# Cross-attention block with layer norms and a top-two expert layer

A Trainium2 kernel in raw Bass, and a series of changes to it. Each change is traced through the code, then its result is given.

The kernel runs four phases, `project`, `attend`, `combine` and `experts`, each a block in which every engine has its own program and only semaphores order engines against each other. `project` normalises `x` in four groups and stores projected rows in DRAM scratch; `attend` loops over 32 batches, projects keys and values chunk by chunk in PSUM, subtracts a row maximum through an extra row of `q[0]` and `kt[1]`, and accumulates outputs and row sums in `pav`. `combine` applies the output projection, the residual, a second norm and the gate, and `experts` adds eight gated ReLU products per row tile. Matrix operands are mostly split into `hi` and `lo` parts, and most products of split operands sum three of the four cross terms. As a rule the last instruction of a producing step increments a semaphore on completion, and consumers inside the loops wait for a count computed from the loop index.

## The inputs

The reference program's inputs, by name, type and shape:

~~~text
x: float32 [32, 56, 512]
ctx_4096: float32 [32, 1500, 512]
L0_xattn_Wq: float32 [1536, 512]
L0_xattn_Wk: float32 [384, 512]
L0_xattn_Wv: float32 [384, 512]
L0_xattn_Wo: float32 [512, 1536]
L0_ffn_W_gate: float32 [512, 8]
L0_ffn_b_gate: float32 [8]
L0_ffn_W_e: float32 [8, 512, 512]
L0_ffn_b_e: float32 [8, 512]
~~~

## The kernel

This version passes the check below. Parts that the changes do not touch are left out, as marked.

~~~python
from contextlib import ExitStack
import concourse.bass as bass
from concourse import mybir
F32 = mybir.dt.float32
F32R = mybir.dt.float32r
U32 = mybir.dt.uint32
ALU = mybir.AluOpType
ACT = mybir.ActivationFunctionType
AX = mybir.AxisListType
P = 128
B, Q, D = 32, 56, 512
S = 1500
H, KV, HD = 16, 4, 96
G = H // KV
E = 8
EPS = 1e-5
SCALE = float(HD) ** -0.5
KT = D // P
ROWS = B * Q
SL = S + Q
GQ = G * Q
KD = KV * HD
HH = H * HD
PIECE = P - HD
KTILES = KD // P
CHUNKS = 3
CS = S // CHUNKS
HALVES_C = 2
KH = KT // HALVES_C
LOADS = CHUNKS * HALVES_C
RAW = 3
VT = 125
VTC = CS // VT
NVT = S // VT
GROUPS = 4
GR = ROWS // GROUPS
RT = 112
GT = GR // RT
MQ = HH // P
MK = MQ + KTILES
NOUT = MK + GT
GB = GR // Q
HALVES = 2 * KV
HALF = GQ // 2
MAXCOLS = [(0, 390), (780, 388)]
PARTS = 2 * HALVES
UNITS = 7
NU = KV * UNITS
SBANKS = 4
AHEAD = 3
PRING = 4
NPROJ = CHUNKS * KTILES + NVT
OT = ROWS // P
HT = HH // P
HEAD_PIECES = [(0, 0, 96, 0), (0, 96, 32, 1), (1, 0, 64, 1), (1, 64, 64, 2), (2, 0, 32, 2), (2, 32, 96, 3)]
def wait_apart(eng, sem, value, waited):
    eng.wait_ge(sem, value)
    eng.sem_inc(waited, 1)
def f(ap):
    return ap.bitcast(F32)
def project(nc, w, io, scratch):
    with ExitStack() as ctx:
        sb = lambda name, shape, dt=F32: ctx.enter_context(nc.sbuf_tensor(name, shape, dt))
        sem = lambda name: ctx.enter_context(nc.semaphore(name))
        wq_raw = sb("wq_raw", [P, KT, HH])
        wkv_raw = sb("wkv_raw", [P, 2, KT, KD])
        wq = [sb(f"wq_{n}", [P, KT, HH], F32R) for n in ("hi", "lo")]
        x = sb("x_group", [RT, GT, D])
        xn = sb("x_normed", [RT, GT, D])
        stats = sb("ln_stats", [RT, GT, 6])
        mv = sb("ln_mean_var", [RT, GT, 2])
        std = sb("ln_std", [RT, GT])
        rstd = sb("ln_rstd", [RT, GT])
        eps = sb("eps_p", [P, 1])
        ident = sb("ident_p", [P, P])
        xt = [sb(f"xt_{n}", [P, KT, GR], F32R) for n in ("hi", "lo")]
        out = [sb(f"proj_out_{n}", [P, 2, GR], F32R) for n in ("hi", "lo")]
        pt = [ctx.enter_context(nc.psum_tensor(f"ps_xt{i}", [P, GR], F32)) for i in range(KT)]
        po = [ctx.enter_context(nc.psum_tensor(f"ps_out{i}", [P, GR], F32)) for i in range(4)]
        waited = sem("waited_p")
        x_loaded = sem("x_loaded")
        w_loaded = [sem(f"w_loaded{i}") for i in range(3)]
        consts = sem("consts_ready")
        stats_done, mv_done, std_done, rstd_done = sem("stats_done"), sem("mv_done"), sem("std_done"), sem("rstd_done")
        normed = sem("normed")
        turned = sem("turned")
        xt_hi, xt_lo = sem("xt_hi_ready"), sem("xt_lo_ready")
        w_hi, w_lo = sem("w_hi_ready"), sem("w_lo_ready")
        out_done = sem("out_done")
        out_hi, out_lo = sem("out_hi_ready"), sem("out_lo_ready")
        stored = [sem(f"stored{i}") for i in range(2)]
        xg = io["x"].rearrange("(g t r) d -> g r t d", t=GT, r=RT)
        qk_d = [s.rearrange("(g b) m q -> g m b q", b=GB) for s in scratch["qk"]]
        v_d = [s.rearrange("(g t r) n -> g t r n", t=GT, r=RT) for s in scratch["v"]]
        def uses(i):
            return len(range(i, NOUT, 2))
        with nc.Block() as block:
            @block.sync
            def _(sp):
                sp.dma_start(x[:], xg[0]).then_inc(x_loaded, 16)
                sp.dma_start(wq_raw[:, :, 0:HH // 2], io["wq"][:, :, 0:HH // 2]).then_inc(w_loaded[0], 16)
                sp.dma_start(wq_raw[:, :, HH // 2:], io["wq"][:, :, HH // 2:]).then_inc(w_loaded[1], 16)
                sp.dma_start(wkv_raw[:, 0], io["wk"]).then_inc(w_loaded[2], 16)
                sp.dma_start(wkv_raw[:, 1], io["wv"]).then_inc(w_loaded[2], 16)
                def group(g, more):
                    if more:
                        sp.wait_ge(normed, g * GT + GT)
                        sp.dma_start(x[:], xg[g + 1]).then_inc(x_loaded, 16)
                    for n in range(NOUT):
                        sp.wait_ge(out_lo, g * NOUT + n + 1)
                        for i in range(2):
                            if n < MK:
                                src = f(out[i][:, n % 2, :]).rearrange("p (b q) -> p b q", q=Q)
                                dst = qk_d[i][g, n * P:(n + 1) * P]
                            else:
                                src, dst = f(out[i][0:RT, n % 2, 0:KD]), v_d[i][g, n - MK]
                            sp.dma_start(dst, src).then_inc(stored[n % 2], 16)
                with sp.Fori(0, GROUPS - 1) as g:
                    group(g, True)
                group(GROUPS - 1, False)
                for i in range(2):
                    sp.wait_ge(stored[i], 32 * GROUPS * uses(i))
            @block.gpsimd
            def _(pool):
                pool.memset(eps[:], EPS).then_inc(consts, 1)
                pool.memset(ident[:], 0.0).then_inc(consts, 1)
                pool.wait_ge(consts, 2)
                pool.affine_select(out=ident[:], in_=ident[:], compare_op=ALU.not_equal, fill=1.0, base=0,
                                   pattern=[[-1, P]], channel_multiplier=1).then_inc(consts, 1)
            @block.scalar
            def _(act):
                def norm_scale(g):
                    act.wait_ge(mv_done, g * GT + GT)
                    act.activation(std[:], mv[:, :, 1], ACT.Sqrt, bias=eps[0:RT]).then_inc(std_done, 1)
                def split_out(g, n):
                    act.wait_ge(out_done, g * NOUT + n + 1)
                    act.wait_ge(stored[n % 2], g * (32 * uses(n % 2)) + 32 * (n // 2))
                    R, N = (P, GR) if n < MK else (RT, KD)
# ... lines 139 to 163 left out
                with act.Fori(0, GROUPS - 1) as g:
                    group(g, True)
                group(GROUPS - 1, False)
            @block.vector
            def _(dve):
                def moments(g):
                    dve.wait_ge(x_loaded, g * 16 + 16)
                    for t in range(GT):
                        dve.bn_stats(stats[:, t, :], x[:, t, :]).then_inc(stats_done, 1)
                    for t in range(GT):
                        wait_apart(dve, stats_done, g * GT + t + 1, waited)
                        dve.bn_aggr(mv[:, t, :], stats[:, t, :]).then_inc(mv_done, 1)
                def norm(g):
                    dve.wait_ge(std_done, g + 1)
                    dve.wait_ge(turned, g * KT)
                    dve.reciprocal(rstd[:], std[:]).then_inc(rstd_done, 1)
                    dve.wait_ge(rstd_done, g + 1)
                    for t in range(GT):
                        dve.tensor_scalar(xn[:, t, :], x[:, t, :], mv[:, t, 0:1], rstd[:, t:t + 1],
                                          ALU.subtract, ALU.mult).then_inc(normed, 1)
                def split_out(g, n):
                    dve.wait_ge(out_hi, g * NOUT + n + 1)
                    R, N = (P, GR) if n < MK else (RT, KD)
# ... lines 187 to 216 left out
            def _(pe):
                pe.wait_ge(consts, 3)
                def turn(g):
                    pe.wait_ge(normed, g * GT + GT)
                    pe.wait_ge(xt_lo, g * KT)
                    for k in range(KT):
                        for t in range(GT):
                            mm = pe.transpose(pt[k][:, t * RT:(t + 1) * RT], xn[:, t, k * P:(k + 1) * P], ident[0:RT, 0:RT])
                        mm.then_inc(turned, 1)
                def product(g, n):
                    if n < 4:
# ... lines 228 to 231 left out
                    for j in range(3 * KT):
# ... lines 233 to 236 left out
                        else:
                            t = n - MK
                            mm = pe.matmul(po[n % 4][0:RT, 0:KD], xt[a][:, k, t * RT:(t + 1) * RT], w["wv"][b][:, k, :],
                                           start=(j == 0), stop=(j == last))
                    mm.then_inc(out_done, 1)
                def group(g):
                    turn(g)
# ... lines 244 to 251 left out
def attend(nc, w, io, scratch):
    with ExitStack() as ctx:
        sb = lambda name, shape, dt=F32: ctx.enter_context(nc.sbuf_tensor(name, shape, dt))
        sem = lambda name: ctx.enter_context(nc.semaphore(name))
        raw = sb("ctx_raw", [P, RAW, KH, CS])
        ct = [sb(f"ctx_{n}", [P, CHUNKS, KT, CS], F32R) for n in ("hi", "lo")]
        kt = [sb("keys_hi", [HD, KV, SL], F32R), sb("keys_lo", [HD + 1, KV, SL], F32R)]
        vt_hi = sb("values_hi", [VT, NVT + 1, KV, HD + 1], F32R)
        vt_lo = sb("values_lo", [VT, NVT + 1, KV, HD], F32R)
        q = [sb("queries_hi", [HD + 1, KV * GQ], F32R), sb("queries_lo", [HD, KV * GQ], F32R)]
        pr = sb("probs", [VT, 2, 2 * GQ])
        prs = [sb(f"probs_{n}", [VT, PRING, 2 * GQ], F32R) for n in ("hi", "lo")]
        mpart = sb("max_parts", [HALF, HALVES, 2])
        mrow = sb("max_rows", [HALF, HALVES])
        mdiag = prs[1][0:HALF, 0:2, 0:KV * HALF]
        negident = sb("neg_ident", [HALF, HALF])
        ones = sb("ones_a", [HALF, P], F32R)
        osb = sb("attended", [HD + 1, 2, GQ])
        pproj = [ctx.enter_context(nc.psum_tensor(f"ps_proj{i}", [P, 512], F32)) for i in range(2)]
        psc = ctx.enter_context(nc.psum_tensor("ps_scores", [P, SBANKS, 512], F32))
        pav = ctx.enter_context(nc.psum_tensor("ps_attended", [P, 2, 512], F32))
        ctx_loaded = [sem(f"ctx_loaded{i}") for i in range(RAW)]
        qk_loaded, v_loaded = sem("qk_loaded"), sem("v_loaded")
        cleared = sem("ident_cleared")
        consts = sem("consts_ready_a")
        ctx_hi, ctx_lo = sem("ctx_hi_ready"), sem("ctx_lo_ready")
        proj_done = sem("proj_done")
        proj_hi, proj_lo = sem("proj_hi_ready"), sem("proj_lo_ready")
        maxmm_done, max_done = sem("max_scores_done"), sem("max_done")
        mrow_done, mdiag_done, mb_done, mneg_done = sem("max_rows_done"), sem("max_diag_done"), sem("max_spread"), sem("max_in_queries")
        scores_done, exp_done, p_hi, p_lo = sem("scores_done"), sem("exp_done"), sem("p_hi_ready"), sem("p_lo_ready")
        pv_done = sem("pv_done")
        o_copied, z_done = sem("o_copied"), sem("z_inverted")
# ... lines 285 to 288 left out
        with nc.Block() as block:
            @block.sync
            def _(sp):
                def load_qk(b):
                    for i in range(2):
                        sp.dma_start(f(q[i][0:HD, :]).rearrange("d (h q) -> d h q", q=Q),
                                     qk_d[i][b, 0:HH].rearrange("(h d) q -> d h q", d=HD)).then_inc(qk_loaded, 16)
                        rows = qk_d[i][b, HH:HH + KD].rearrange("(i r) q -> i r q", r=P)
                        sp.dma_start(f(kt[i][0:HD, 0:KTILES, S:SL]),
                                     rows[:, 0:HD].rearrange("i r q -> r i q")).then_inc(qk_loaded, 16)
                        for j in range(KTILES):
                            sp.dma_start(f(kt[i][j * PIECE:(j + 1) * PIECE, KTILES, S:SL]),
                                         rows[j, HD:P]).then_inc(qk_loaded, 16)
                def load_v(b):
# ... lines 303 to 327 left out
                    sp.wait_ge(scores_done, b * NU + NU)
                    load_qk(b + 1)
                    sp.wait_ge(pv_done, b * NU + NU)
                    load_v(b + 1)
                store(B - 1)
                for i in range(2):
                    sp.wait_ge(stored[i], B * KV // 2 * 32)
            @block.gpsimd
            def _(pool):
                pool.memset(negident[:], 0.0).then_inc(cleared, 1)
                pool.wait_ge(cleared, 1)
                pool.affine_select(out=negident[:], in_=negident[:], compare_op=ALU.not_equal, fill=-1.0, base=0,
                                   pattern=[[-1, HALF]], channel_multiplier=1).then_inc(consts, 1)
                def split_lo(b, n):
                    pool.wait_ge(ctx_hi, b * LOADS + n + 1)
                    c, k = n // HALVES_C, n % HALVES_C * KH
                    pool.tensor_tensor(ct[1][:, c, k:k + KH], raw[:, n % RAW], f(ct[0][:, c, k:k + KH]),
                                       ALU.subtract).then_inc(ctx_lo, 1)
                with pool.Fori(0, B) as b:
                    for n in range(LOADS):
                        split_lo(b, n)
            @block.scalar
            def _(act):
# ... lines 351 to 355 left out
                def keys(b, c, i):
                    s = slice(c * CS, (c + 1) * CS)
                    n = c * KTILES + i
                    act.wait_ge(proj_done, b * NPROJ + n + 1)
                    act.copy(kt[0][0:HD, i, s], pproj[n % 2][0:HD, 0:CS])
                    act.copy(kt[0][i * PIECE:(i + 1) * PIECE, KTILES, s], pproj[n % 2][HD:P, 0:CS]).then_inc(proj_hi, 1)
                def values(b, t):
                    n = CHUNKS * KTILES + t
                    act.wait_ge(proj_done, b * NPROJ + n + 1)
                    act.copy(vt_hi[:, t, :, 0:HD], pproj[n % 2][0:VT, 0:KD].rearrange("p (h d) -> p h d", d=HD)).then_inc(proj_hi, 1)
                def exp(b, u):
                    j = u % UNITS
                    R, N = (VT, 2 * GQ) if j < UNITS - 1 else (Q, GQ)
# ... lines 369 to 371 left out
                def probs_hi(b, u):
                    j = u % UNITS
                    R, N = (VT, 2 * GQ) if j < UNITS - 1 else (Q, GQ)
# ... lines 375 to 377 left out
                def take_out(b, h):
                    act.wait_ge(pv_done, b * NU + (h + 1) * UNITS)
                    act.wait_ge(stored[h % 2], b * 64 + 32 * (h // 2))
                    act.copy(osb[0:HD, h % 2, :], pav[0:HD, h % 2, 0:GQ]).then_inc(o_copied, 1)
                def batch(b, more):
                    for c in range(CHUNKS):
                        for i in range(KTILES):
                            keys(b, c, i)
                    for t in range(NVT):
                        values(b, t)
                        if more and t in (4, 8):
                            act.wait_ge(proj_done, b * NPROJ + CHUNKS * KTILES + t)
                            split_ctx(b + 1, t // VTC - 1)
                    act.wait_ge(mb_done, b + 1)
                    act.copy(q[0][HD:HD + 1, :], pav[HD:HD + 1, :, 0:KV * HALF]).then_inc(mneg_done, 1)
                    for u in range(NU + 1):
                        if u < NU:
# ... lines 395 to 402 left out
                    take_out(b, KV - 1)
                for c in range(CHUNKS):
                    split_ctx(0, c)
                with act.Fori(0, B - 1) as b:
                    batch(b, True)
                batch(B - 1, False)
            @block.vector
            def _(dve):
                dve.memset(f(ones[:]), 1.0).then_inc(consts, 1)
                dve.memset(f(vt_hi[:, :, :, HD:HD + 1]), 1.0).then_inc(consts, 1)
                dve.memset(f(kt[1][HD:HD + 1]), 1.0).then_inc(consts, 1)
                dve.wait_ge(consts, 4)
                def keys(b, c, i):
                    s = slice(c * CS, (c + 1) * CS)
                    n = c * KTILES + i
                    dve.wait_ge(proj_hi, b * NPROJ + n + 1)
                    dve.tensor_tensor(kt[1][0:HD, i, s], pproj[n % 2][0:HD, 0:CS], f(kt[0][0:HD, i, s]), ALU.subtract)
                    piece = slice(i * PIECE, (i + 1) * PIECE)
                    dve.tensor_tensor(kt[1][piece, KTILES, s], pproj[n % 2][HD:P, 0:CS], f(kt[0][piece, KTILES, s]),
                                      ALU.subtract).then_inc(proj_lo, 1)
                def values(b, t):
                    n = CHUNKS * KTILES + t
                    dve.wait_ge(proj_hi, b * NPROJ + n + 1)
                    dve.tensor_tensor(vt_lo[:, t], pproj[n % 2][0:VT, 0:KD].rearrange("p (h d) -> p h d", d=HD),
                                      f(vt_hi[:, t, :, 0:HD]), ALU.subtract).then_inc(proj_lo, 1)
                def part_max(b, p):
                    dve.wait_ge(maxmm_done, b * PARTS + p + 1)
                    N = MAXCOLS[p % 2][1]
                    k = 2 * (p % 2)
                    dve.tensor_reduce(mpart[:, p // 2, p % 2:p % 2 + 1], psc[0:HALF, k:k + 2, 0:N], AX.XY, ALU.max).then_inc(max_done, 1)
                def row_max(b):
# ... lines 434 to 436 left out
                    for i in range(2):
                        shape = [HALF, KV, HALF]
                        dve.tensor_tensor(mdiag[:, i, :].rearrange("p (a b) -> p a b", a=KV),
                                          negident[:].unsqueeze(1).broadcast_to(shape),
                                          mrow[:, i * KV:(i + 1) * KV].unsqueeze(2).broadcast_to(shape),
                                          ALU.mult).then_inc(mdiag_done, 1)
                def probs_lo(b, u):
                    j = u % UNITS
                    R, N = (VT, 2 * GQ) if j < UNITS - 1 else (Q, GQ)
# ... lines 446 to 448 left out
                def invert(b, h):
                    dve.wait_ge(pv_done, b * NU + (h + 1) * UNITS)
                    dve.wait_ge(stored[h % 2], b * 64 + 32 * (h // 2))
                    dve.reciprocal(osb[HD:HD + 1, h % 2, :], pav[HD:HD + 1, h % 2, 0:GQ]).then_inc(z_done, 1)
                with dve.Fori(0, B) as b:
                    for c in range(CHUNKS):
                        for i in range(KTILES):
                            keys(b, c, i)
                    for t in range(NVT):
                        values(b, t)
                        for p in (2 * t, 2 * t + 1):
# ... lines 460 to 462 left out
                            row_max(b)
                    for u in range(NU):
                        probs_lo(b, u)
                        if u >= 9 and (u - 9) % UNITS == AHEAD - 2:
                            invert(b, (u - 9) // UNITS)
                    invert(b, KV - 1)
            @block.tensor
            def _(pe):
                TERMS = ((0, 0), (0, 1), (1, 0))
                pe.wait_ge(consts, 4)
                def project_keys(b, c, i):
                    n = c * KTILES + i
                    if i == 0:
                        pe.wait_ge(ctx_lo, b * LOADS + (c + 1) * HALVES_C)
                    pe.wait_ge(proj_lo, b * NPROJ + max(n - 1, 0))
                    for j in range(3 * KT):
                        a, v = TERMS[j % 3]
                        mm = pe.matmul(pproj[n % 2][:, 0:CS], w["wk"][a][:, j // 3, i * P:(i + 1) * P], ct[v][:, c, j // 3, :],
                                       start=(j == 0), stop=(j == 3 * KT - 1))
                    mm.then_inc(proj_done, 1)
                def project_values(b, t):
                    n = CHUNKS * KTILES + t
                    pe.wait_ge(proj_lo, b * NPROJ + n - 1)
                    s = slice(t % VTC * VT, (t % VTC + 1) * VT)
                    for j in range(3 * KT):
                        a, v = TERMS[j % 3]
                        mm = pe.matmul(pproj[n % 2][0:VT, 0:KD], ct[a][:, t // VTC, j // 3, s], w["wv"][v][:, j // 3, :],
                                       start=(j == 0), stop=(j == 3 * KT - 1))
                    mm.then_inc(proj_done, 1)
                def max_scores(b, p):
                    if p == 0:
# ... lines 494 to 498 left out
                    for i in range(2):
                        mm = pe.matmul(psc[0:HALF, 2 * (p % 2) + i, 0:N], q[0][0:HD, h * HALF:(h + 1) * HALF],
                                       kt[0][:, h // 2, first + i * N:first + (i + 1) * N], start=True, stop=True)
                    mm.then_inc(maxmm_done, 1)
                def spread_max(b):
                    pe.wait_ge(mdiag_done, 2 * b + 2)
                    pe.wait_ge(o_copied, b * KV)
                    pe.wait_ge(z_done, b * KV)
                    for i in range(2):
                        mm = pe.matmul(pav[:, i, 0:KV * HALF], ones[:], mdiag[:, i, :], start=True, stop=True)
                    mm.then_inc(mb_done, 1)
                def scores(b, u):
                    h, j = u // UNITS, u % UNITS
# ... lines 512 to 518 left out
                    for n, t in enumerate(tiles):
                        s = slice(t * VT, min((t + 1) * VT, SL))
                        R = s.stop - s.start
                        o = psc[0:R, u % SBANKS, n * GQ:(n + 1) * GQ]
                        c = slice(h * GQ, (h + 1) * GQ)
                        pe.matmul(o, kt[1][:, h, s], q[0][:, c], start=True, stop=False)
                        pe.matmul(o, kt[0][:, h, s], q[1][:, c], start=False, stop=False)
                        mm = pe.matmul(o, kt[0][:, h, s], q[0][0:HD, c], start=False, stop=True)
                    mm.then_inc(scores_done, 1)
                def weigh(b, u):
                    h, j = u // UNITS, u % UNITS
# ... lines 530 to 533 left out
                    if j == 0 and h >= 2:
                        pe.wait_ge(o_copied, b * KV + h - 1)
                        pe.wait_ge(z_done, b * KV + h - 1)
                    tiles = (2 * j, 2 * j + 1) if j < UNITS - 1 else (NVT,)
                    for n, t in enumerate(tiles):
                        R = VT if t < NVT else Q
                        c = slice(n * GQ, (n + 1) * GQ)
                        o = pav[0:HD + 1, h % 2, 0:GQ]
                        hi, lo = (x[0:R, u % PRING, c] for x in prs)
                        pe.matmul(o, vt_hi[0:R, t, h], hi, start=(t == 0), stop=False)
                        pe.matmul(pav[0:HD, h % 2, 0:GQ], vt_lo[0:R, t, h], hi, start=False, stop=False)
                        mm = pe.matmul(o, vt_hi[0:R, t, h], lo, start=False, stop=(t == NVT))
                    mm.then_inc(pv_done, 1)
                with pe.Fori(0, B) as b:
                    for c in range(CHUNKS):
                        for i in range(KTILES):
                            project_keys(b, c, i)
                    for t in range(NVT):
                        project_values(b, t)
                        for p in (2 * t, 2 * t + 1):
                            if p < PARTS:
                                max_scores(b, p)
                        if t == NVT - 2:
                            spread_max(b)
                    for u in range(AHEAD):
# ... lines 559 to 563 left out
def combine(nc, io, scratch):
    with ExitStack() as ctx:
        sb = lambda name, shape, dt=F32: ctx.enter_context(nc.sbuf_tensor(name, shape, dt))
        sem = lambda name: ctx.enter_context(nc.semaphore(name))
        wo_raw = sb("wo_raw", [P, HT, D])
        wo = [sb(f"wo_{n}", [P, HT, D], F32R) for n in ("hi", "lo")]
        wg = sb("w_gate", [P, KT, E])
        bg = sb("b_gate", [1, E])
# ... lines 572 to 578 left out
        an = sb("att_scaled", [P, HT, P])
        ats = [sb(f"att_{n}", [P, HT, P], F32R) for n in ("hi", "lo")]
        x = sb("x_rows", [P, 2, D])
        x1 = sb("x1", [P, 2, D + E])
# ... lines 583 to 588 left out
        sel = sb("selected", [P, E])
        po = [ctx.enter_context(nc.psum_tensor(f"ps_o{i}", [P, D], F32)) for i in range(2)]
        pt = ctx.enter_context(nc.psum_tensor("ps_t", [P, KT, P], F32))
        pg = ctx.enter_context(nc.psum_tensor("ps_g", [P, E], F32))
        loaded = [sem(f"rows_loaded{i}") for i in range(2)]
        w_loaded, small_loaded, consts = sem("wo_loaded"), sem("small_loaded"), sem("consts_g")
        w_hi, w_lo = sem("wo_hi_ready"), sem("wo_lo_ready")
        scaled, a_hi, a_lo = sem("att_scaled_done"), sem("att_hi_ready"), sem("att_lo_ready")
        o_done, x1_done = sem("o_done"), sem("x1_done")
        waited = sem("waited_g")
        chain, std_done, normed = sem("dve_chain"), sem("std_done_g"), sem("normed_g")
        turned, xt_done, g_done, gate_done = sem("turned_g"), sem("xt_ready"), sem("gate_logits"), sem("gate_done")
        stored = [sem(f"rows_stored{i}") for i in range(2)]
        att_v = scratch["att"].rearrange("(k p) r -> p k r", p=P)
        x_v = io["x"].rearrange("(t r) d -> t r d", r=P)
        CHAIN = 9
        ROW_LOADS = 16 * (2 + len(HEAD_PIECES))
        with nc.Block() as block:
            @block.sync
            def _(sp):
                def load(t, s):
                    cols = bass.ds(t * P, P)
                    sp.dma_start(att[:, s], att_v[:, :, cols]).then_inc(loaded[s], 16)
                    sp.dma_start(x[:, s], x_v[t]).then_inc(loaded[s], 16)
                    for k, p0, n, h in HEAD_PIECES:
                        src = scratch["rz"][:, cols].rearrange("(a h) r -> h a r", h=4)[h:h + 1]
                        sp.dma_start(rz[p0:p0 + n, s].rearrange("p (a k) r -> p a k r", k=3)[:, :, k, :],
                                     src.broadcast_to([n, HT // 3, P])).then_inc(loaded[s], 16)
                def store(t, s):
                    sp.wait_ge(gate_done, t + 1)
                    sp.dma_start(scratch["x1"][t], x1[:, s]).then_inc(stored[s], 16)
                    sp.wait_ge(xt_done, t + 1)
                    sp.dma_start(scratch["xt"][t], xt[:, s]).then_inc(stored[s], 16)
                load(0, 0)
                sp.dma_start(wo_raw[:], io["wo"]).then_inc(w_loaded, 16)
                sp.dma_start(wg[:], io["wg"]).then_inc(small_loaded, 16)
                sp.dma_start(bg[:], io["bg"]).then_inc(small_loaded, 16)
                load(1, 1)
                def tile(t, s, more):
                    if more:
                        sp.wait_ge(x1_done, t + 1)
                        load(t + 2, s)
                    store(t, s)
                with sp.Fori(0, OT // 2 - 1) as i:
                    for s in range(2):
                        tile(2 * i + s, s, True)
                for s in range(2):
                    tile(OT - 2 + s, s, False)
                for s in range(2):
                    sp.wait_ge(stored[s], 32 * OT // 2)
            @block.gpsimd
            def _(pool):
                pool.memset(eps[:], EPS).then_inc(consts, 1)
                pool.memset(ones[:], 1.0).then_inc(consts, 1)
                pool.memset(ident[:], 0.0).then_inc(consts, 1)
                pool.iota(iota_u[:], pattern=[[1, E]], base=0, channel_multiplier=0).then_inc(consts, 1)
                pool.wait_ge(consts, 4)
                pool.affine_select(out=ident[:], in_=ident[:], compare_op=ALU.not_equal, fill=1.0, base=0,
                                   pattern=[[-1, P]], channel_multiplier=1).then_inc(consts, 1)
                pool.tensor_copy(iota[:], iota_u[:]).then_inc(consts, 1)
            @block.scalar
            def _(act):
                act.wait_ge(consts, 6)
                act.wait_ge(w_loaded, 16)
                for k in range(3):
                    third = slice(k * HT // 3, (k + 1) * HT // 3)
                    act.copy(wo[0][:, third], wo_raw[:, third]).then_inc(w_hi, 1)
                def split(t):
                    act.wait_ge(scaled, t + 1)
                    act.wait_ge(o_done, t)
                    act.copy(ats[0][:], an[:]).then_inc(a_hi, 1)
                def spread(t):
                    act.wait_ge(chain, t * CHAIN + 2)
                    act.activation(std[:], mv[:, 1:2], ACT.Sqrt, bias=eps[:]).then_inc(std_done, 1)
                with act.Fori(0, OT // 2) as i:
                    for s in range(2):
                        t = 2 * i + s
                        split(t)
                        spread(t)
                        act.wait_ge(turned, t + 1)
                        act.wait_ge(stored[s], 32 * i)
                        act.copy(xt[:, s], pt[:]).then_inc(xt_done, 1)
            @block.vector
            def _(dve):
                dve.wait_ge(consts, 6)
                for k in range(3):
                    dve.wait_ge(w_hi, k + 1)
                    third = slice(k * HT // 3, (k + 1) * HT // 3)
                    dve.tensor_tensor(wo[1][:, third], wo_raw[:, third], f(wo[0][:, third]), ALU.subtract).then_inc(w_lo, 1)
                def scale(t, i, s):
                    dve.wait_ge(loaded[s], i * ROW_LOADS + ROW_LOADS)
                    dve.wait_ge(a_lo, t)
                    dve.tensor_tensor(an[:], att[:, s], rz[:, s], ALU.mult).then_inc(scaled, 1)
                with dve.Fori(0, OT // 2) as i:
                    for s in range(2):
                        t = 2 * i + s
                        at = lambda k: t * CHAIN + k
                        scale(t, i, s)
                        dve.wait_ge(a_hi, t + 1)
                        dve.tensor_tensor(ats[1][:], an[:], f(ats[0][:]), ALU.subtract).then_inc(a_lo, 1)
                        dve.wait_ge(o_done, t + 1)
                        dve.wait_ge(stored[s], 32 * i)
                        dve.tensor_tensor(x1[:, s, 0:D], po[s][:], x[:, s], ALU.add).then_inc(x1_done, 1)
                        dve.wait_ge(x1_done, t + 1)
                        dve.bn_stats(stats[:], x1[:, s, 0:D]).then_inc(chain, 1)
                        wait_apart(dve, chain, at(1), waited)
                        dve.bn_aggr(mv[:], stats[:]).then_inc(chain, 1)
                        dve.wait_ge(std_done, t + 1)
                        dve.reciprocal(rstd[:], std[:]).then_inc(chain, 1)
                        dve.wait_ge(chain, at(3))
                        dve.wait_ge(turned, t)
                        dve.tensor_scalar(xn[:], x1[:, s, 0:D], mv[:, 0:1], rstd[:], ALU.subtract, ALU.mult).then_inc(normed, 1)
                        dve.wait_ge(g_done, t + 1)
                        dve.tensor_copy(lg[:], pg[:]).then_inc(chain, 1)
                        wait_apart(dve, chain, at(4), waited)
                        dve.max(top[:], lg[:]).then_inc(chain, 1)
                        wait_apart(dve, chain, at(5), waited)
                        dve.max_index(topi[:], top[:], lg[:]).then_inc(chain, 1)
                        dve.wait_ge(chain, at(6))
                        dve.tensor_copy(topf[:], topi[:]).then_inc(chain, 1)
                        dve.wait_ge(chain, at(7))
                        dve.tensor_scalar(sel[:], iota[:], topf[:, 0:1], 0.5, ALU.is_equal, ALU.mult).then_inc(chain, 1)
                        dve.tensor_scalar(lg[:], iota[:], topf[:, 1:2], 0.5, ALU.is_equal, ALU.mult).then_inc(chain, 1)
                        dve.wait_ge(chain, at(9))
                        dve.tensor_tensor(x1[:, s, D:D + E], sel[:], lg[:], ALU.add).then_inc(gate_done, 1)
            @block.tensor
            def _(pe):
                pe.wait_ge(consts, 6)
                pe.wait_ge(small_loaded, 32)
                with pe.Fori(0, OT // 2) as i:
                    for s in range(2):
                        t = 2 * i + s
                        pe.wait_ge(a_lo, t + 1)
                        pe.wait_ge(w_lo, 3)
                        n = 3 * HT
                        for j in range(n):
                            a, v = ((0, 0), (0, 1), (1, 0))[j % 3]
                            mm = pe.matmul(po[s][:], ats[a][:, j // 3, :], wo[v][:, j // 3, :], start=(j == 0), stop=(j == n - 1))
                        mm.then_inc(o_done, 1)
                        pe.wait_ge(normed, t + 1)
                        for k in range(KT):
                            mm = pe.transpose(pt[:, k, :], xn[:, k * P:(k + 1) * P], ident[:])
                        mm.then_inc(turned, 1)
                        pe.wait_ge(xt_done, t + 1)
                        for k in range(KT):
                            pe.matmul(pg[:], xt[:, s, k, :], wg[:, k, :], start=(k == 0), stop=False)
                        pe.matmul(pg[:], ones[:], bg[:], start=False, stop=True).then_inc(g_done, 1)
def experts(nc, io, scratch, out_d):
    with ExitStack() as ctx:
        sb = lambda name, shape, dt=F32: ctx.enter_context(nc.sbuf_tensor(name, shape, dt))
        sem = lambda name: ctx.enter_context(nc.semaphore(name))
        BANKS, YRING = 4, 2
# ... lines 741 to 752 left out
        po = [ctx.enter_context(nc.psum_tensor(f"ps_e{i}", [P, D], F32)) for i in range(BANKS)]
# ... lines 754 to 762 left out
        with nc.Block() as block:
            @block.sync
            def _(sp):
                def load(t, s):
                    sp.dma_start(xt[:, s], scratch["xt"][t]).then_inc(loaded[s], 16)
                    sp.dma_start(x1[:, s], scratch["x1"][t]).then_inc(loaded[s], 16)
                load(0, 0)
                sp.dma_start(be_raw[:], io["be"]).then_inc(b_loaded, 16)
                for e in range(E):
                    if e >= 2:
                        sp.wait_ge(w_lo, e - 1)
                    sp.dma_start(we_raw[:, e % 2], io["we"][:, e]).then_inc(w_loaded[e % 2], 16)
                    if e == 1:
                        load(1, 1)
                        sp.wait_ge(b_lo, 1)
                        sp.dma_start(f(be[E:2 * E, :]), f(be_lo[:])).then_inc(b_moved, 16)
                def tile(t, s, more):
                    sp.wait_ge(acc_done, t * E + E)
                    if more:
                        load(t + 2, s)
                    sp.dma_start(out_v[t], acc[:, s]).then_inc(stored[s], 16)
                with sp.Fori(0, OT // 2 - 1) as i:
                    for s in range(2):
                        tile(2 * i + s, s, True)
                for s in range(2):
                    tile(OT - 2 + s, s, False)
                for s in range(2):
                    sp.wait_ge(stored[s], 16 * OT // 2)
            @block.gpsimd
            def _(pool):
                pool.memset(pick_f[:], 0.0).then_inc(consts, 1)
                for n in range(2):
                    pool.wait_ge(consts, n + 1)
                    pool.affine_select(out=pick_f[:], in_=pick_f[:], compare_op=ALU.not_equal, fill=1.0, base=-E * n,
                                       pattern=[[-1, E], [0, P]], channel_multiplier=1).then_inc(consts, 1)
            @block.scalar
            def _(act):
                def split(t, i, s):
                    act.wait_ge(loaded[s], i * 32 + 32)
                    act.copy(xs[0][:, s], xt[:, s]).then_inc(x_hi, 1)
                split(0, 0, 0)
                act.wait_ge(b_loaded, 16)
                act.copy(be[0:E, :], be_raw[:]).then_inc(b_hi, 1)
                for e in range(E):
                    act.wait_ge(w_loaded[e % 2], 16 * (e // 2) + 16)
                    act.copy(we[0][:, e], we_raw[:, e % 2]).then_inc(w_hi, 1)
                def tile(i, s, more):
                    t = 2 * i + s
                    for e in range(E):
                        act.wait_ge(e_done, t * E + e + 1)
                        act.wait_ge(acc_done, t * E + max(e - 1, 0))
                        act.activation(y[:, e % YRING], po[e % BANKS][:], ACT.Relu, scale=x1[:, s, D + e:D + e + 1]).then_inc(relu_done, 1)
                        if e == 2 and more:
                            split(t + 1, i + s, 1 - s)
                with act.Fori(0, OT // 2 - 1) as i:
                    for s in range(2):
                        tile(i, s, True)
                for s in range(2):
                    tile(OT // 2 - 1, s, s == 0)
            @block.vector
            def _(dve):
                def split(t, s):
                    dve.wait_ge(x_hi, t + 1)
                    dve.tensor_tensor(xs[1][:, s], xt[:, s], f(xs[0][:, s]), ALU.subtract).then_inc(x_lo, 1)
                split(0, 0)
                dve.wait_ge(b_hi, 1)
                dve.tensor_tensor(be_lo[:], be_raw[:], f(be[0:E, :]), ALU.subtract).then_inc(b_lo, 1)
                dve.wait_ge(consts, 3)
                dve.tensor_copy(pick[:], pick_f[:]).then_inc(consts, 1)
                for e in range(E):
                    dve.wait_ge(w_hi, e + 1)
                    dve.tensor_tensor(we[1][:, e], we_raw[:, e % 2], f(we[0][:, e]), ALU.subtract).then_inc(w_lo, 1)
                def tile(i, s, more):
                    t = 2 * i + s
                    dve.wait_ge(stored[s], 16 * i)
                    for e in range(E):
                        dve.wait_ge(relu_done, t * E + e + 1)
                        dve.wait_ge(acc_done, t * E + e)
                        dve.tensor_tensor(acc[:, s], x1[:, s, 0:D] if e == 0 else acc[:, s], y[:, e % YRING], ALU.add).then_inc(acc_done, 1)
                        if e == 2 and more:
                            split(t + 1, 1 - s)
                with dve.Fori(0, OT // 2 - 1) as i:
                    for s in range(2):
                        tile(i, s, True)
                for s in range(2):
                    tile(OT // 2 - 1, s, s == 0)
            @block.tensor
            def _(pe):
                pe.wait_ge(consts, 4)
                pe.wait_ge(b_moved, 16)
                with pe.Fori(0, OT // 2) as i:
                    for s in range(2):
                        t = 2 * i + s
                        pe.wait_ge(x_lo, t + 1)
                        for e in range(E):
                            pe.wait_ge(w_lo, e + 1)
                            pe.wait_ge(relu_done, t * E + max(e - BANKS + 1, 0))
                            for j in range(3 * KT):
                                a, v = ((0, 0), (0, 1), (1, 0))[j % 3]
                                pe.matmul(po[e % BANKS][:], xs[a][:, s, j // 3, :], we[v][:, e, j // 3, :], start=(j == 0), stop=False)
                            pe.matmul(po[e % BANKS][:], pick[:, e, :], be[:], start=False, stop=True).then_inc(e_done, 1)
def build(nc, io, out_d):
    scratch = {
        "qk": [nc.dram_tensor(f"qk_{n}", (B, HH + KD, Q), F32, kind="Internal").ap() for n in ("hi", "lo")],
        "v": [nc.dram_tensor(f"v_{n}", (ROWS, KD), F32, kind="Internal").ap() for n in ("hi", "lo")],
        "att": nc.dram_tensor("att_t", (HH, ROWS), F32, kind="Internal").ap(),
        "rz": nc.dram_tensor("rz", (H, ROWS), F32, kind="Internal").ap(),
        "x1": nc.dram_tensor("x1_gate", (OT, P, D + E), F32, kind="Internal").ap(),
        "xt": nc.dram_tensor("xt_normed", (OT, P, KT * P), F32, kind="Internal").ap(),
    }
    scratch["xt"] = scratch["xt"].rearrange("t p (k r) -> t p k r", k=KT)
    with ExitStack() as ctx:
        w = {name: [ctx.enter_context(nc.sbuf_tensor(f"{name}_{n}", [P, KT, KD], F32R)) for n in ("hi", "lo")]
# ... lines 876 to 880 left out
def kernel(x, ctx_4096, L0_xattn_Wq, L0_xattn_Wk, L0_xattn_Wv, L0_xattn_Wo, L0_ffn_W_gate, L0_ffn_b_gate,
# ... lines 882 to 905 left out
    io = {k: nc.dram_tensor(f"in_{k}", v.shape, F32, kind="ExternalInput").ap() for k, v in arrays.items()}
    out_d = nc.dram_tensor("out", (ROWS, D), F32, kind="ExternalOutput").ap()
# ... lines 908 to 911 left out
~~~

## The check

Each version is built for the chip and then run in the instruction-level simulator with its race detector on. The run must end, and the outputs must be finite and agree with the reference within bounds. A version can fail by a data race (a PSUM bank conflict among them), a semaphore race, a deadlock, NaN or inf, wrong values, a read of memory that it has not written, or a refusal by the build. The simulator fills memory that was never written with NaN and refuses most reads of bytes that still belong to an earlier tile.

## Change 1, to the kernel above

~~~diff
--- before.py
+++ after.py
@@ -53,9 +53,6 @@
 OT = ROWS // P
 HT = HH // P
 HEAD_PIECES = [(0, 0, 96, 0), (0, 96, 32, 1), (1, 0, 64, 1), (1, 64, 64, 2), (2, 0, 32, 2), (2, 32, 96, 3)]
-def wait_apart(eng, sem, value, waited):
-    eng.wait_ge(sem, value)
-    eng.sem_inc(waited, 1)
 def f(ap):
     return ap.bitcast(F32)
 def project(nc, w, io, scratch):
@@ -77,7 +74,6 @@
         out = [sb(f"proj_out_{n}", [P, 2, GR], F32R) for n in ("hi", "lo")]
         pt = [ctx.enter_context(nc.psum_tensor(f"ps_xt{i}", [P, GR], F32)) for i in range(KT)]
         po = [ctx.enter_context(nc.psum_tensor(f"ps_out{i}", [P, GR], F32)) for i in range(4)]
-        waited = sem("waited_p")
         x_loaded = sem("x_loaded")
         w_loaded = [sem(f"w_loaded{i}") for i in range(3)]
         consts = sem("consts_ready")
@@ -171,7 +167,7 @@
                     for t in range(GT):
                         dve.bn_stats(stats[:, t, :], x[:, t, :]).then_inc(stats_done, 1)
                     for t in range(GT):
-                        wait_apart(dve, stats_done, g * GT + t + 1, waited)
+                        dve.wait_ge(stats_done, g * GT + t + 1)
                         dve.bn_aggr(mv[:, t, :], stats[:, t, :]).then_inc(mv_done, 1)
                 def norm(g):
                     dve.wait_ge(std_done, g + 1)
@@ -272,7 +268,6 @@
         pav = ctx.enter_context(nc.psum_tensor("ps_attended", [P, 2, 512], F32))
         ctx_loaded = [sem(f"ctx_loaded{i}") for i in range(RAW)]
         qk_loaded, v_loaded = sem("qk_loaded"), sem("v_loaded")
-        cleared = sem("ident_cleared")
         consts = sem("consts_ready_a")
         ctx_hi, ctx_lo = sem("ctx_hi_ready"), sem("ctx_lo_ready")
         proj_done = sem("proj_done")
@@ -334,8 +329,8 @@
                     sp.wait_ge(stored[i], B * KV // 2 * 32)
             @block.gpsimd
             def _(pool):
-                pool.memset(negident[:], 0.0).then_inc(cleared, 1)
-                pool.wait_ge(cleared, 1)
+                pool.memset(negident[:], 0.0).then_inc(consts, 1)
+                pool.wait_ge(consts, 1)
                 pool.affine_select(out=negident[:], in_=negident[:], compare_op=ALU.not_equal, fill=-1.0, base=0,
                                    pattern=[[-1, HALF]], channel_multiplier=1).then_inc(consts, 1)
                 def split_lo(b, n):
@@ -411,7 +406,7 @@
                 dve.memset(f(ones[:]), 1.0).then_inc(consts, 1)
                 dve.memset(f(vt_hi[:, :, :, HD:HD + 1]), 1.0).then_inc(consts, 1)
                 dve.memset(f(kt[1][HD:HD + 1]), 1.0).then_inc(consts, 1)
-                dve.wait_ge(consts, 4)
+                dve.wait_ge(consts, 5)
                 def keys(b, c, i):
                     s = slice(c * CS, (c + 1) * CS)
                     n = c * KTILES + i
@@ -469,7 +464,7 @@
             @block.tensor
             def _(pe):
                 TERMS = ((0, 0), (0, 1), (1, 0))
-                pe.wait_ge(consts, 4)
+                pe.wait_ge(consts, 5)
                 def project_keys(b, c, i):
                     n = c * KTILES + i
                     if i == 0:
@@ -541,8 +536,8 @@
                         o = pav[0:HD + 1, h % 2, 0:GQ]
                         hi, lo = (x[0:R, u % PRING, c] for x in prs)
                         pe.matmul(o, vt_hi[0:R, t, h], hi, start=(t == 0), stop=False)
-                        pe.matmul(pav[0:HD, h % 2, 0:GQ], vt_lo[0:R, t, h], hi, start=False, stop=False)
-                        mm = pe.matmul(o, vt_hi[0:R, t, h], lo, start=False, stop=(t == NVT))
+                        pe.matmul(o, vt_hi[0:R, t, h], lo, start=False, stop=False)
+                        mm = pe.matmul(pav[0:HD, h % 2, 0:GQ], vt_lo[0:R, t, h], hi, start=False, stop=(t == NVT))
                     mm.then_inc(pv_done, 1)
                 with pe.Fori(0, B) as b:
                     for c in range(CHUNKS):
@@ -595,7 +590,6 @@
         w_hi, w_lo = sem("wo_hi_ready"), sem("wo_lo_ready")
         scaled, a_hi, a_lo = sem("att_scaled_done"), sem("att_hi_ready"), sem("att_lo_ready")
         o_done, x1_done = sem("o_done"), sem("x1_done")
-        waited = sem("waited_g")
         chain, std_done, normed = sem("dve_chain"), sem("std_done_g"), sem("normed_g")
         turned, xt_done, g_done, gate_done = sem("turned_g"), sem("xt_ready"), sem("gate_logits"), sem("gate_done")
         stored = [sem(f"rows_stored{i}") for i in range(2)]
@@ -691,7 +685,7 @@
                         dve.tensor_tensor(x1[:, s, 0:D], po[s][:], x[:, s], ALU.add).then_inc(x1_done, 1)
                         dve.wait_ge(x1_done, t + 1)
                         dve.bn_stats(stats[:], x1[:, s, 0:D]).then_inc(chain, 1)
-                        wait_apart(dve, chain, at(1), waited)
+                        dve.wait_ge(chain, at(1))
                         dve.bn_aggr(mv[:], stats[:]).then_inc(chain, 1)
                         dve.wait_ge(std_done, t + 1)
                         dve.reciprocal(rstd[:], std[:]).then_inc(chain, 1)
@@ -700,9 +694,9 @@
                         dve.tensor_scalar(xn[:], x1[:, s, 0:D], mv[:, 0:1], rstd[:], ALU.subtract, ALU.mult).then_inc(normed, 1)
                         dve.wait_ge(g_done, t + 1)
                         dve.tensor_copy(lg[:], pg[:]).then_inc(chain, 1)
-                        wait_apart(dve, chain, at(4), waited)
+                        dve.wait_ge(chain, at(4))
                         dve.max(top[:], lg[:]).then_inc(chain, 1)
-                        wait_apart(dve, chain, at(5), waited)
+                        dve.wait_ge(chain, at(5))
                         dve.max_index(topi[:], top[:], lg[:]).then_inc(chain, 1)
                         dve.wait_ge(chain, at(6))
                         dve.tensor_copy(topf[:], topi[:]).then_inc(chain, 1)
~~~

The change drops `wait_apart` for plain waits, counts the `negident` memset on `consts` instead of `cleared` with thresholds raised to five, and reorders the matmuls in `weigh`. Two things are to be checked: whether `pool.wait_ge(consts, 1)` can be met only by the memset of `negident`, and whether every row of `pav` is fully accumulated when `pv_done` is incremented.

In `attend`, `consts` now has five adders of one each: `pool.memset(negident[:], 0.0)`, the `pool.affine_select` on `negident`, and the vector engine's memsets of `ones`, `vt_hi` and `kt[1]`. The three vector memsets stand behind no wait in their block, so the one of `ones` can finish while `negident` is still being zeroed, and it takes `consts` from 0 to 1. Then `pool.wait_ge(consts, 1)` passes on another engine's increment. The Trainium skill's page "GPSIMD Engine Reference" says that completion gates only what waits on the semaphore and does not hold back the next Pool instruction. The in-place `affine_select` is therefore not ordered after the zeros: a semaphore race.

In `weigh`, row `HD` takes its last term from the `vt_hi` by `lo` matmul, one ahead of the matmul that carries `pv_done`. The skill's page "PSUM — Partial Sum Buffer" has matmuls complete in program order, so every row of `pav` is accumulated. The waits for 5 need all five adders, and the plain waits keep their values. The race at `negident` breaks the version.

Verdict: it fails with a semaphore race.

Result: the version failed with a semaphore race.

~~~text
SemaphoreRace: Pool (I-1302) waits for semaphore $125 consts_ready_a >= 1, which can be met by Pool (I-1298) (incremented it to 1) and also by DVE (I-1954) (incremented it to 2), DVE (I-1955) (incremented it to 3), DVE (I-1956) (incremented it to 4): on hardware the wait may pass after either.
~~~

## Change 2, to the kernel above

~~~diff
--- before.py
+++ after.py
@@ -272,7 +272,6 @@
         pav = ctx.enter_context(nc.psum_tensor("ps_attended", [P, 2, 512], F32))
         ctx_loaded = [sem(f"ctx_loaded{i}") for i in range(RAW)]
         qk_loaded, v_loaded = sem("qk_loaded"), sem("v_loaded")
-        cleared = sem("ident_cleared")
         consts = sem("consts_ready_a")
         ctx_hi, ctx_lo = sem("ctx_hi_ready"), sem("ctx_lo_ready")
         proj_done = sem("proj_done")
@@ -334,8 +333,8 @@
                     sp.wait_ge(stored[i], B * KV // 2 * 32)
             @block.gpsimd
             def _(pool):
-                pool.memset(negident[:], 0.0).then_inc(cleared, 1)
-                pool.wait_ge(cleared, 1)
+                pool.memset(negident[:], 0.0).then_inc(consts, 1)
+                pool.wait_ge(consts, 1)
                 pool.affine_select(out=negident[:], in_=negident[:], compare_op=ALU.not_equal, fill=-1.0, base=0,
                                    pattern=[[-1, HALF]], channel_multiplier=1).then_inc(consts, 1)
                 def split_lo(b, n):
@@ -411,7 +410,7 @@
                 dve.memset(f(ones[:]), 1.0).then_inc(consts, 1)
                 dve.memset(f(vt_hi[:, :, :, HD:HD + 1]), 1.0).then_inc(consts, 1)
                 dve.memset(f(kt[1][HD:HD + 1]), 1.0).then_inc(consts, 1)
-                dve.wait_ge(consts, 4)
+                dve.wait_ge(consts, 5)
                 def keys(b, c, i):
                     s = slice(c * CS, (c + 1) * CS)
                     n = c * KTILES + i
@@ -469,7 +468,7 @@
             @block.tensor
             def _(pe):
                 TERMS = ((0, 0), (0, 1), (1, 0))
-                pe.wait_ge(consts, 4)
+                pe.wait_ge(consts, 5)
                 def project_keys(b, c, i):
                     n = c * KTILES + i
                     if i == 0:
@@ -541,8 +540,8 @@
                         o = pav[0:HD + 1, h % 2, 0:GQ]
                         hi, lo = (x[0:R, u % PRING, c] for x in prs)
                         pe.matmul(o, vt_hi[0:R, t, h], hi, start=(t == 0), stop=False)
-                        pe.matmul(pav[0:HD, h % 2, 0:GQ], vt_lo[0:R, t, h], hi, start=False, stop=False)
-                        mm = pe.matmul(o, vt_hi[0:R, t, h], lo, start=False, stop=(t == NVT))
+                        pe.matmul(o, vt_hi[0:R, t, h], lo, start=False, stop=False)
+                        mm = pe.matmul(pav[0:HD, h % 2, 0:GQ], vt_lo[0:R, t, h], hi, start=False, stop=(t == NVT))
                     mm.then_inc(pv_done, 1)
                 with pe.Fori(0, B) as b:
                     for c in range(CHUNKS):
~~~

The change counts the memset of `negident` on `consts` instead of `cleared`, raises two waits to five, and swaps the last two matmuls in `weigh`. Two things are to be checked: whether row `HD` of `pav` is complete though the closing matmul writes rows `0:HD`, and whether `affine_select` on `negident` starts only after its memset, whichever engine increments `consts` first.

`o` is `pav[0:HD + 1, h % 2, 0:GQ]`, 97 rows, and both `vt_hi` matmuls of a tile write it, while the `vt_lo` matmul writes rows 0 to 95. After the swap, row 96 takes its last term from the `lo` matmul of tile `NVT`, one ahead of the matmul with `stop=(t == NVT)`, whose completion increments `pv_done`. Matmuls complete in program order, so that increment covers row 96 too. `start=(t == 0)` stays on the first matmul.

`negident` is zeroed by `pool.memset(negident[:], 0.0)`, which now adds 1 to `consts`. The vector engine's memsets of `ones`, `vt_hi` and `kt[1]` add 1 each to the same semaphore, with no wait in front of them. If `ones` is done first, `consts` is 1 while the zeros are still being written, and `pool.wait_ge(consts, 1)` passes. Issue order on the Pool queue does not make `affine_select` wait for the memset to complete, so this wait was the whole ordering. It can be met by the wrong adder, which is a semaphore race.

Verdict: it fails with a semaphore race.

Result: the version failed with a semaphore race.

~~~text
SemaphoreRace: Pool (I-1310) waits for semaphore $126 consts_ready_a >= 1, which can be met by Pool (I-1306) (incremented it to 1) and also by DVE (I-1962) (incremented it to 2), DVE (I-1963) (incremented it to 3), DVE (I-1964) (incremented it to 4): on hardware the wait may pass after either.
~~~

## Change 3, to the kernel above

This one passes the check and is taken as given; a later change starts from it.

~~~diff
--- before.py
+++ after.py
@@ -77,7 +77,6 @@
         out = [sb(f"proj_out_{n}", [P, 2, GR], F32R) for n in ("hi", "lo")]
         pt = [ctx.enter_context(nc.psum_tensor(f"ps_xt{i}", [P, GR], F32)) for i in range(KT)]
         po = [ctx.enter_context(nc.psum_tensor(f"ps_out{i}", [P, GR], F32)) for i in range(4)]
-        waited = sem("waited_p")
         x_loaded = sem("x_loaded")
         w_loaded = [sem(f"w_loaded{i}") for i in range(3)]
         consts = sem("consts_ready")
@@ -171,7 +170,7 @@
                     for t in range(GT):
                         dve.bn_stats(stats[:, t, :], x[:, t, :]).then_inc(stats_done, 1)
                     for t in range(GT):
-                        wait_apart(dve, stats_done, g * GT + t + 1, waited)
+                        dve.wait_ge(stats_done, g * GT + t + 1)
                         dve.bn_aggr(mv[:, t, :], stats[:, t, :]).then_inc(mv_done, 1)
                 def norm(g):
                     dve.wait_ge(std_done, g + 1)
~~~

## Change 4, on top of change 3

~~~diff
--- before.py
+++ after.py
@@ -50,6 +50,7 @@
 AHEAD = 3
 PRING = 4
 NPROJ = CHUNKS * KTILES + NVT
+NHI = 2 * CHUNKS * KTILES + NVT
 OT = ROWS // P
 HT = HH // P
 HEAD_PIECES = [(0, 0, 96, 0), (0, 96, 32, 1), (1, 0, 64, 1), (1, 64, 64, 2), (2, 0, 32, 2), (2, 32, 96, 3)]
@@ -77,6 +78,7 @@
         out = [sb(f"proj_out_{n}", [P, 2, GR], F32R) for n in ("hi", "lo")]
         pt = [ctx.enter_context(nc.psum_tensor(f"ps_xt{i}", [P, GR], F32)) for i in range(KT)]
         po = [ctx.enter_context(nc.psum_tensor(f"ps_out{i}", [P, GR], F32)) for i in range(4)]
+        waited = sem("waited_p")
         x_loaded = sem("x_loaded")
         w_loaded = [sem(f"w_loaded{i}") for i in range(3)]
         consts = sem("consts_ready")
@@ -271,7 +273,6 @@
         pav = ctx.enter_context(nc.psum_tensor("ps_attended", [P, 2, 512], F32))
         ctx_loaded = [sem(f"ctx_loaded{i}") for i in range(RAW)]
         qk_loaded, v_loaded = sem("qk_loaded"), sem("v_loaded")
-        cleared = sem("ident_cleared")
         consts = sem("consts_ready_a")
         ctx_hi, ctx_lo = sem("ctx_hi_ready"), sem("ctx_lo_ready")
         proj_done = sem("proj_done")
@@ -333,8 +334,8 @@
                     sp.wait_ge(stored[i], B * KV // 2 * 32)
             @block.gpsimd
             def _(pool):
-                pool.memset(negident[:], 0.0).then_inc(cleared, 1)
-                pool.wait_ge(cleared, 1)
+                pool.memset(negident[:], 0.0).then_inc(consts, 1)
+                pool.wait_ge(consts, 1)
                 pool.affine_select(out=negident[:], in_=negident[:], compare_op=ALU.not_equal, fill=-1.0, base=0,
                                    pattern=[[-1, HALF]], channel_multiplier=1).then_inc(consts, 1)
                 def split_lo(b, n):
@@ -410,7 +411,7 @@
                 dve.memset(f(ones[:]), 1.0).then_inc(consts, 1)
                 dve.memset(f(vt_hi[:, :, :, HD:HD + 1]), 1.0).then_inc(consts, 1)
                 dve.memset(f(kt[1][HD:HD + 1]), 1.0).then_inc(consts, 1)
-                dve.wait_ge(consts, 4)
+                dve.wait_ge(consts, 5)
                 def keys(b, c, i):
                     s = slice(c * CS, (c + 1) * CS)
                     n = c * KTILES + i
@@ -468,7 +469,7 @@
             @block.tensor
             def _(pe):
                 TERMS = ((0, 0), (0, 1), (1, 0))
-                pe.wait_ge(consts, 4)
+                pe.wait_ge(consts, 5)
                 def project_keys(b, c, i):
                     n = c * KTILES + i
                     if i == 0:
@@ -540,8 +541,8 @@
                         o = pav[0:HD + 1, h % 2, 0:GQ]
                         hi, lo = (x[0:R, u % PRING, c] for x in prs)
                         pe.matmul(o, vt_hi[0:R, t, h], hi, start=(t == 0), stop=False)
-                        pe.matmul(pav[0:HD, h % 2, 0:GQ], vt_lo[0:R, t, h], hi, start=False, stop=False)
-                        mm = pe.matmul(o, vt_hi[0:R, t, h], lo, start=False, stop=(t == NVT))
+                        pe.matmul(o, vt_hi[0:R, t, h], lo, start=False, stop=False)
+                        mm = pe.matmul(pav[0:HD, h % 2, 0:GQ], vt_lo[0:R, t, h], hi, start=False, stop=(t == NVT))
                     mm.then_inc(pv_done, 1)
                 with pe.Fori(0, B) as b:
                     for c in range(CHUNKS):
@@ -594,7 +595,6 @@
         w_hi, w_lo = sem("wo_hi_ready"), sem("wo_lo_ready")
         scaled, a_hi, a_lo = sem("att_scaled_done"), sem("att_hi_ready"), sem("att_lo_ready")
         o_done, x1_done = sem("o_done"), sem("x1_done")
-        waited = sem("waited_g")
         chain, std_done, normed = sem("dve_chain"), sem("std_done_g"), sem("normed_g")
         turned, xt_done, g_done, gate_done = sem("turned_g"), sem("xt_ready"), sem("gate_logits"), sem("gate_done")
         stored = [sem(f"rows_stored{i}") for i in range(2)]
@@ -690,7 +690,7 @@
                         dve.tensor_tensor(x1[:, s, 0:D], po[s][:], x[:, s], ALU.add).then_inc(x1_done, 1)
                         dve.wait_ge(x1_done, t + 1)
                         dve.bn_stats(stats[:], x1[:, s, 0:D]).then_inc(chain, 1)
-                        wait_apart(dve, chain, at(1), waited)
+                        dve.wait_ge(chain, at(1))
                         dve.bn_aggr(mv[:], stats[:]).then_inc(chain, 1)
                         dve.wait_ge(std_done, t + 1)
                         dve.reciprocal(rstd[:], std[:]).then_inc(chain, 1)
@@ -699,9 +699,9 @@
                         dve.tensor_scalar(xn[:], x1[:, s, 0:D], mv[:, 0:1], rstd[:], ALU.subtract, ALU.mult).then_inc(normed, 1)
                         dve.wait_ge(g_done, t + 1)
                         dve.tensor_copy(lg[:], pg[:]).then_inc(chain, 1)
-                        wait_apart(dve, chain, at(4), waited)
+                        dve.wait_ge(chain, at(4))
                         dve.max(top[:], lg[:]).then_inc(chain, 1)
-                        wait_apart(dve, chain, at(5), waited)
+                        dve.wait_ge(chain, at(5))
                         dve.max_index(topi[:], top[:], lg[:]).then_inc(chain, 1)
                         dve.wait_ge(chain, at(6))
                         dve.tensor_copy(topf[:], topi[:]).then_inc(chain, 1)
~~~

The change moves the `negident` memset's count from `cleared` to `consts` with thresholds of five, reorders matmuls in `weigh`, uses plain waits in `combine`, and declares `NHI` and `waited_p`. Two things are to be checked: whether a value of one on `consts` proves to the `pool` queue that `negident` is cleared, and whether the waits on `chain` alone order `bn_aggr`, `max` and `max_index`.

`consts` in `attend` is now raised by the Pool memset of `negident`, by `affine_select`, and by three vector memsets, of `ones`, `vt_hi` and `kt[1]`: five adders of 1. The Pool memset and the vector memsets begin on separate engines with no wait between them. Suppose `ones` finishes first: `consts` is 1, `pool.wait_ge(consts, 1)` passes, and the zeros of `negident` need not have landed. A Pool instruction is not held back until the one before it completes, so `affine_select`, which reads `negident` in place, has lost its only ordering. A value of one proves that some memset is done, not which. This is a semaphore race.

On `chain`, tile t adds 9, and the wait at(9) near its end collects them all. Before `bn_aggr`, `max` and `max_index` exactly 1, 4 and 5 increments of the tile have been issued, and the waits ask for at(1), at(4) and at(5), so these three are ordered. `NHI` and the `waited_p` semaphore order nothing. The wait on `consts` is what fails.

Verdict: it fails with a semaphore race.

Result: the version failed with a semaphore race.

~~~text
SemaphoreRace: Pool (I-1302) waits for semaphore $126 consts_ready_a >= 1, which can be met by Pool (I-1298) (incremented it to 1) and also by DVE (I-1954) (incremented it to 2), DVE (I-1955) (incremented it to 3), DVE (I-1956) (incremented it to 4): on hardware the wait may pass after either.
~~~

## Change 5, to the kernel above

~~~diff
--- before.py
+++ after.py
@@ -691,7 +691,7 @@
                         dve.tensor_tensor(x1[:, s, 0:D], po[s][:], x[:, s], ALU.add).then_inc(x1_done, 1)
                         dve.wait_ge(x1_done, t + 1)
                         dve.bn_stats(stats[:], x1[:, s, 0:D]).then_inc(chain, 1)
-                        wait_apart(dve, chain, at(1), waited)
+                        dve.wait_ge(chain, at(1))
                         dve.bn_aggr(mv[:], stats[:]).then_inc(chain, 1)
                         dve.wait_ge(std_done, t + 1)
                         dve.reciprocal(rstd[:], std[:]).then_inc(chain, 1)
@@ -700,9 +700,9 @@
                         dve.tensor_scalar(xn[:], x1[:, s, 0:D], mv[:, 0:1], rstd[:], ALU.subtract, ALU.mult).then_inc(normed, 1)
                         dve.wait_ge(g_done, t + 1)
                         dve.tensor_copy(lg[:], pg[:]).then_inc(chain, 1)
-                        wait_apart(dve, chain, at(4), waited)
+                        dve.wait_ge(chain, at(4))
                         dve.max(top[:], lg[:]).then_inc(chain, 1)
-                        wait_apart(dve, chain, at(5), waited)
+                        dve.wait_ge(chain, at(5))
                         dve.max_index(topi[:], top[:], lg[:]).then_inc(chain, 1)
                         dve.wait_ge(chain, at(6))
                         dve.tensor_copy(topf[:], topi[:]).then_inc(chain, 1)
~~~

The change replaces the three `wait_apart` calls in `combine` by plain waits on `chain` at the same values, leaving `waited_g` declared. Two things are to be checked: whether `bn_aggr`, `max` and `max_index` each start only after the write of `stats`, `lg` or `top` they read, and whether nothing in `combine` depends on the increments of `waited`.

Each tile adds `CHAIN = 9` to `chain`, all from the vector engine: `bn_stats` 1, `bn_aggr` 2, `reciprocal` 3, the copy of `pg` into `lg` 4, `max` 5, `max_index` 6, the copy into `topf` 7, and the two `tensor_scalar` writes of `sel` and `lg` 8 and 9. The wait for at(9) gathers a tile's nine before the next tile begins. When `bn_aggr` is reached, 9t+1 increments have been issued and `dve.wait_ge(chain, at(1))` asks for all of them, so `stats` is written. Before `max`, 9t+4 are issued and at(4) is asked for, so `lg` is written. Before `max_index`, at(5) covers both `lg` and `top`. Each wait needs every increment issued so far, so none can stand in for another.

`wait_apart` added its `sem_inc` to `waited`, never to `chain`, so the nine-per-tile count is unchanged, as is the scalar engine's `act.wait_ge(chain, t * CHAIN + 2)`. The five engine programs of `combine` are printed whole, and none waits on `waited`. The semaphore stays at 0 and holds up nobody.

Verdict: it passes the check.

Result: the version passed the check.
